# Separate last-sequence attention schedule, with scores alternating between two PSUM bank pairs

A Trainium2 kernel in raw Bass, reviewed for correctness before it was run.

## The reference

~~~python
import numpy as np
import jax
import jax.numpy as jnp
def _softmax(x, axis=-1):
    return jax.nn.softmax(x, axis=axis)
def _gelu(x):
    return jax.nn.gelu(x, approximate=True)
def _silu(x):
    return jax.nn.silu(x)
def _sigmoid(x):
    return jax.nn.sigmoid(x)
def _layernorm(x, axis=-1, eps=1e-05):
    m = jnp.mean(x, axis=axis, keepdims=True)
    v = jnp.var(x, axis=axis, keepdims=True)
    return (x - m) / jnp.sqrt(v + eps)
def _scatter_add(tgt, idx, src, axis=0):
    return tgt.at[idx].add(src)
def _segment_sum(src, seg, n):
    return jax.ops.segment_sum(src, seg, n)
kernel_name = 'mk_macaron_d1_jaxref_r8_d13f30'
def setup_inputs(seed: int=0):
    np.random.seed(seed)
    _w = jnp.asarray
    def _L0_attn_setup():
        import jax, jax.numpy as jnp
        import numpy as np
        from jax import lax
        BLOCK_LEN = 128
        NEG_INF = -1000000000.0
        key = jax.random.key(seed)
        ks = jax.random.split(key, 8)
        N, L, Dm = (2, 1024, 512)
        W, H, dh = (128, 16, 64)
        s = lambda fan: 1.0 / np.sqrt(fan)
        return {'inputs': jax.random.normal(ks[0], (N, L, Dm), jnp.float32), 'conv_w': jax.random.normal(ks[1], (3, Dm, 3 * W), jnp.float32) * s(3 * Dm), 'conv_b': jnp.zeros((3 * W,), jnp.float32), 'wq': jax.random.normal(ks[2], (W, H, dh), jnp.float32) * s(W), 'bq': jnp.zeros((H, dh), jnp.float32), 'wk': jax.random.normal(ks[3], (W, H, dh), jnp.float32) * s(W), 'bk': jnp.zeros((H, dh), jnp.float32), 'wv': jax.random.normal(ks[4], (W, H, dh), jnp.float32) * s(W), 'bv': jnp.zeros((H, dh), jnp.float32), 'wo': jax.random.normal(ks[5], (H, dh, W), jnp.float32) * s(H * dh), 'bo': jnp.zeros((W,), jnp.float32), 'proj_w': jax.random.normal(ks[6], (W, Dm), jnp.float32) * s(W), 'proj_b': jnp.zeros((Dm,), jnp.float32)}
    _L0_attn_in = _L0_attn_setup()
    def _L0_ffn_setup():
        import jax, jax.numpy as jnp
        import numpy as np
        HID, INTER = (512, 1792)
        B, S = (2, 256)
        def _binary_diff_weight(w, base):
            d = w - base
            coeff = jnp.mean(jnp.abs(d))
            return base + coeff * jnp.sign(d)
        key = jax.random.key(seed)
        ks = jax.random.split(key, 7)
        return {'hidden_states': jax.random.normal(ks[0], (B, S, HID), dtype=jnp.float32), 'w1': jax.random.normal(ks[1], (INTER, HID), dtype=jnp.float32) * 0.02, 'mean_w1': jax.random.normal(ks[2], (INTER, HID), dtype=jnp.float32) * 0.02, 'w2': jax.random.normal(ks[3], (HID, INTER), dtype=jnp.float32) * 0.02, 'mean_w2': jax.random.normal(ks[4], (HID, INTER), dtype=jnp.float32) * 0.02, 'w3': jax.random.normal(ks[5], (INTER, HID), dtype=jnp.float32) * 0.02, 'mean_w3': jax.random.normal(ks[6], (INTER, HID), dtype=jnp.float32) * 0.02}
    _L0_ffn_in = _L0_ffn_setup()
    _d = {'L0_attn_inputs': _L0_attn_in['inputs'], 'L0_attn_conv_w': _L0_attn_in['conv_w'], 'L0_attn_conv_b': _L0_attn_in['conv_b'], 'L0_attn_wq': _L0_attn_in['wq'], 'L0_attn_bq': _L0_attn_in['bq'], 'L0_attn_wk': _L0_attn_in['wk'], 'L0_attn_bk': _L0_attn_in['bk'], 'L0_attn_wv': _L0_attn_in['wv'], 'L0_attn_bv': _L0_attn_in['bv'], 'L0_attn_wo': _L0_attn_in['wo'], 'L0_attn_bo': _L0_attn_in['bo'], 'L0_attn_proj_w': _L0_attn_in['proj_w'], 'L0_attn_proj_b': _L0_attn_in['proj_b'], 'L0_ffn_w1': _L0_ffn_in['w1'], 'L0_ffn_mean_w1': _L0_ffn_in['mean_w1'], 'L0_ffn_w2': _L0_ffn_in['w2'], 'L0_ffn_mean_w2': _L0_ffn_in['mean_w2'], 'L0_ffn_w3': _L0_ffn_in['w3'], 'L0_ffn_mean_w3': _L0_ffn_in['mean_w3']}
    _x0 = _d['L0_attn_inputs']
    _d['L0_attn_inputs'] = jax.random.normal(jax.random.fold_in(jax.random.key(seed), 1), (4, 256, 512), dtype=_x0.dtype)
    del _x0
    return _d
def reference(L0_attn_inputs, L0_attn_conv_w, L0_attn_conv_b, L0_attn_wq, L0_attn_bq, L0_attn_wk, L0_attn_bk, L0_attn_wv, L0_attn_bv, L0_attn_wo, L0_attn_bo, L0_attn_proj_w, L0_attn_proj_b, L0_ffn_w1, L0_ffn_mean_w1, L0_ffn_w2, L0_ffn_mean_w2, L0_ffn_w3, L0_ffn_mean_w3):
    def _L0_attn_ref(inputs, conv_w, conv_b, wq, bq, wk, bk, wv, bv, wo, bo, proj_w, proj_b):
        import jax, jax.numpy as jnp
        import numpy as np
        from jax import lax
        BLOCK_LEN = 128
        NEG_INF = -1000000000.0
        N, L, Dm = inputs.shape
        x = lax.conv_general_dilated(inputs, conv_w, window_strides=(1,), padding='SAME', dimension_numbers=('NWC', 'WIO', 'NWC')) + conv_b
        q, k, v = jnp.split(x, 3, axis=-1)
        W_ = q.shape[-1]
        nb = L // BLOCK_LEN
        q = q.reshape(N * nb, BLOCK_LEN, W_)
        k = k.reshape(N * nb, BLOCK_LEN, W_)
        v = v.reshape(N * nb, BLOCK_LEN, W_)
        dh = wq.shape[-1]
        qh = jnp.einsum('btd,dhe->bthe', q, wq) + bq
        kh = jnp.einsum('btd,dhe->bthe', k, wk) + bk
        vh = jnp.einsum('btd,dhe->bthe', v, wv) + bv
        scale = 1.0 / jnp.sqrt(jnp.asarray(dh, qh.dtype))
        scores = jnp.einsum('bqhe,bkhe->bhqk', qh * scale, kh)
        causal = jnp.tril(jnp.ones((BLOCK_LEN, BLOCK_LEN), bool))
        scores = jnp.where(causal, scores, NEG_INF)
        p = jax.nn.softmax(scores, axis=-1)
        o = jnp.einsum('bhqk,bkhe->bqhe', p, vh)
        o = jnp.einsum('bqhe,hed->bqd', o, wo) + bo
        o = o.reshape(N, L, W_)
        return o @ proj_w + proj_b
    def _L0_ffn_ref(hidden_states, w1, mean_w1, w2, mean_w2, w3, mean_w3):
        import jax, jax.numpy as jnp
        import numpy as np
        HID, INTER = (512, 1792)
        B, S = (2, 256)
        def _binary_diff_weight(w, base):
            d = w - base
            coeff = jnp.mean(jnp.abs(d))
            return base + coeff * jnp.sign(d)
        W1 = _binary_diff_weight(w1, mean_w1)
        W2 = _binary_diff_weight(w2, mean_w2)
        W3 = _binary_diff_weight(w3, mean_w3)
        gate = jnp.einsum('bsh,ih->bsi', hidden_states, W1)
        up = jnp.einsum('bsh,ih->bsi', hidden_states, W3)
        h = jax.nn.silu(gate) * up
        return jnp.einsum('bsi,hi->bsh', h, W2)
    x = L0_attn_inputs
    x = x + 0.5 * _L0_ffn_ref(_layernorm(x, axis=-1), L0_ffn_w1, L0_ffn_mean_w1, L0_ffn_w2, L0_ffn_mean_w2, L0_ffn_w3, L0_ffn_mean_w3)
    x = x + _L0_attn_ref(_layernorm(x, axis=-1), L0_attn_conv_w, L0_attn_conv_b, L0_attn_wq, L0_attn_bq, L0_attn_wk, L0_attn_bk, L0_attn_wv, L0_attn_bv, L0_attn_wo, L0_attn_bo, L0_attn_proj_w, L0_attn_proj_b)
    x = x + 0.5 * _L0_ffn_ref(_layernorm(x, axis=-1), L0_ffn_w1, L0_ffn_mean_w1, L0_ffn_w2, L0_ffn_mean_w2, L0_ffn_w3, L0_ffn_mean_w3)
    return x
_drawn_inputs = setup_inputs
def setup_inputs(seed=0):
    import zlib
    import numpy as np
    out = dict(_drawn_inputs(seed))
    spreads = {'L0_attn_conv_b': (0.0, 0.1),
     'L0_attn_bq': (0.0, 0.411),
     'L0_attn_bk': (0.0, 0.8),
     'L0_attn_bv': (0.0, 0.1),
     'L0_attn_bo': (0.0, 0.1),
     'L0_attn_proj_b': (0.0, 0.1)}
    factors = {}
    for name, (base, spread) in spreads.items():
        noise = np.random.default_rng([zlib.crc32(name.encode()), seed]).standard_normal(out[name].shape)
        drawn = base * np.exp(spread * noise) if base else spread * noise
        out[name] = jnp.asarray(drawn.astype(out[name].dtype))
    for name, factor in factors.items():
        out[name] = (out[name] * factor).astype(out[name].dtype)
    return out
~~~

## The kernel before

This version passed the check below.

Parts that the change does not touch are left out, as marked.

~~~python
from contextlib import ExitStack
import concourse.bass as bass
from concourse import mybir
F32 = mybir.dt.float32
F32R = mybir.dt.float32r
I32 = mybir.dt.int32
I8 = mybir.dt.int8
ALU = mybir.AluOpType
ACT = mybir.ActivationFunctionType
AX_X = mybir.AxisListType.X
P = 128
BANK = 512
TOK = 1024
DM = 512
INTER = 1792
SEQS = 4
SEQ = TOK // SEQS
HALF = 512
KT = DM // P
NT = INTER // P
HT = HALF // P
W = 128
HEADS = 16
DH = 64
HD = HEADS * DH
BLK = 128
TAPS = 3
NEG = -1e30
EPS = 1e-5
RSQRT_MAGIC = float(0x5F3759DF)
RING = 4
CH1 = NT // 2
DIFF_DVE = (5, 6)
PREFETCH = 2
SCALE = DH ** -0.5
CONV_OUT = 3 * W
AW = TAPS * KT * CONV_OUT // BANK + 2 * HD // BANK
ST = SEQ // P
MT = HD // P
GH = 8
UNITS = ST * HEADS // GH
B_CONV, B_Q, B_K, B_V, B_O = 0, 3, 3 + MT, 3 + 2 * MT, 3 + 3 * MT
TURNED = 2
CONV = (2, 5, 8)
F_CV = CONV[2]
HEADS_IN = {3: (0, 0), 4: (0, 2), 6: (1, 0), 7: (1, 2), 9: (0, 4), 10: (0, 6), 11: (1, 4), 12: (1, 6)}
KEYS_OF = {m: f for f, (keys, m) in HEADS_IN.items() if keys}
F_V, FRONT = 13, 14
def at_least(eng, sem, value):
    if not (isinstance(value, int) and value <= 0):
        eng.wait_ge(sem, value)
def macaron(nc, x_in, w_in, base_in, attw_in, bias_in, projb_in, scratch, out):
    with ExitStack() as ctx:
        def at(name, shape, offset, dt=F32):
            return nc.alloc_sbuf_tensor_at(name, [P] + shape, dt, offset=offset)
        def sem(name):
            return ctx.enter_context(nc.semaphore(name))
        COMMON = 640
# ... lines 59 to 84 left out
        WTS = o + 53248
# ... lines 86 to 128 left out
        xs = at("xs", [ST, DM], R3 + 57344)
        def columns(part, first, n):
            return part[:, :, :].rearrange("p c n -> p (c n)")[:, first:first + n]
        def conv_w(part, tap, k, m):
            return columns(part, (tap * KT + k) * CONV_OUT + m * W, W)
        K_COL = TAPS * KT * CONV_OUT
        Q_COL = K_COL + HD
        bank = [ctx.enter_context(nc.psum_tensor(f"bank{i}", [P, BANK], F32)) for i in range(8)]
# ... lines 137 to 206 left out
        y_hi = sem("y_hi")
        y_lo = sem("y_lo")
        out_done = sem("out_done")
        x_attended = sem("x_attended")
        def chunk_slot(k):
            return k % RING, k // RING + 1
        def pool_diffs(k):
            return k + 1 - sum(1 for c in DIFF_DVE if c < k)
        def ring_steps(eng, body):
            for t in range(4):
# ... lines 217 to 220 left out
            for t in range(NT - 2, NT):
                body(t, t, 0)
        def tile_of(m, i):
            return wts[:, m, bass.ds(i, 1), :].rearrange("p a n -> p (a n)")
        def small_chunk(m, tt, j):
            k = CH1 + (m - 1) * NT + tt
            return k % RING, j + (k // RING + 1)
        def before(m):
            return CH1 + (m - 1) * NT
        head_rows = [slice(0, DH), slice(DH, P)]
        def key_place(parts, m, rows):
            return parts[m // 4][rows, m % 4, :, rows.start // DH, :]
        def m_place(part, q):
            group = part[:, GH * (q // 2):GH * (q // 2 + 1), :].rearrange("p (k e) n -> p k e n", e=2)
            return group[:, :, q % 2, :]
        def split_of(f):
            return f + 1 if f < F_CV else f
        block = ctx.enter_context(nc.Block())
        @block.sync
        def _(sp):
            def load_chunk1(k):
                at_least(sp, abs_done, k - RING + 1)
                at_least(sp, sign_done, k - RING + 1)
                slot, _ = chunk_slot(k)
                sp.dma_start(raw[:, slot, :], w_in[:, 1024 * k:1024 * (k + 1)]).then_inc(raw_loaded[slot], 16)
                sp.dma_start(wts[:, 0, 2 * k:2 * k + 2, :].rearrange("p t n -> p (t n)"),
                             base_in[:, 1024 * k:1024 * (k + 1)]).then_inc(raw_loaded[slot], 16)
            def load_small_chunk(m, t, tt, j):
                if m == 1:
                    at_least(sp, abs_done, t + (before(m) - RING + 1))
                at_least(sp, sign_done, t + (before(m) - RING + 1))
                slot, _ = small_chunk(m, tt, j)
                cols = bass.ds(t * 512 + m * NT * 512, 512)
                sp.dma_start(raw[:, slot, 0:512], w_in[:, cols]).then_inc(raw_loaded[slot], 16)
                sp.dma_start(tile_of(m, t), base_in[:, cols]).then_inc(raw_loaded[slot], 16)
            def load_attw_chunk(c, slot):
                at_least(sp, aw_hi, c - 1)
                at_least(sp, aw_lo, c - 1)
                sp.dma_start(aw_raw[:, slot, :], attw_in[:, bass.ds(c * BANK, BANK)]).then_inc(aw_loaded[slot], 16)
            def load_attw(c0, c1, first):
                if first:
                    sp.wait_ge(sign_done, before(3))
# ... lines 263 to 306 left out
        def _(pool):
# ... lines 308 to 314 left out
            pool.affine_select(out=mask_f[:, :, :], in_=mask_f[:, :, :], compare_op=ALU.is_ge, fill=NEG,
                               base=0, pattern=[[0, 4], [-1, BLK]], channel_multiplier=1).then_inc(mask_ready, 1)
            for k in range(CH1):
                if k not in DIFF_DVE:
# ... lines 319 to 332 left out
            for part in (kT_h[0], kT_l[0], kT_h[1], kT_l[1]):
                for e in range(2):
                    rows = slice(e * DH, (e + 1) * DH)
                    pool.memset(part[rows, :, :, 1 - e, :].bitcast(F32), 0.0).then_inc(zeros_ready, 1)
            pool.wait_ge(zeros_ready, 8)
            pool.wait_ge(small_loaded, 32)
# ... lines 339 to 344 left out
        def _(act):
# ... lines 346 to 353 left out
            def small_sign(m, t, tt, j):
# ... lines 355 to 359 left out
                ins.then_inc(sign_done, 1)
            def xT_high(p, first=0, last=KT):
                for k in range(first, last):
                    act.wait_ge(xT_done, KT * p + k + 1)
# ... lines 364 to 373 left out
            def w13_high(i, base, b):
                at_least(act, up_done, i + (base - NT - 1))
                act.activation(w13_h[:, b, :, :], wts[:, 0:2, bass.ds(i, 1), :].rearrange("p a b n -> p a (b n)"),
                               ACT.Copy).then_inc(w13_hi, 1)
            def w2_high(i, base, b, first):
                if first:
                    act.wait_ge(w2_formed, i + 1)
                at_least(act, down_done, i + (base - 1))
                act.activation(w2_h[:, b, :], tile_of(2, i), ACT.Copy).then_inc(w2_hi, 1)
            def hid_high(i, base, b, first):
                act.wait_ge(hid_ready, i + (base + 1))
                at_least(act, down_done, i + (base - 1))
# ... lines 386 to 453 left out
            passes(1, False)
            def high(out, in_, bias_column=None):
                if bias_column is None:
                    return act.activation(out, in_, ACT.Copy)
                return act.activation(out, in_, ACT.Identity, bias=bias_column)
            def front(n, f):
                act.wait_ge(front_done, n * FRONT + (f + 1))
                src = ps_front[f % 3]
                if f < TURNED:
                    ins = high(xp_h[:, 2 * f:2 * f + 2, 1:SEQ + 1], src[:, :].rearrange("p (k n) -> p k n", k=2))
# ... lines 464 to 466 left out
                elif f in HEADS_IN:
                    keys, m0 = HEADS_IN[f]
                    for t in range(2):
                        m, cols = m0 + t, slice(t * SEQ, (t + 1) * SEQ)
                        if not keys:
                            ins = high(qT_h[:, m, :], src[:, cols], bias[:, B_Q + m:B_Q + m + 1])
                        else:
                            for rows in head_rows:
                                ins = high(key_place(kT_h, m, rows), src[rows, cols].rearrange("p (b n) -> p b n", b=ST),
                                           bias[rows, B_K + m:B_K + m + 1])
                else:
                    ins = high(vt_h[:, :, :].rearrange("p b n -> p (b n)"), src[:, 0:SEQ])
                ins.then_inc(front_hi, 1)
            def exps(s, u):
                act.wait_ge(max_ready, s * UNITS + (u + 1))
                for e in range(2):
                    for k in range(4):
                        h = 4 * e + k
                        ins = act.activation(probs[:, u % 2, h * BLK:(h + 1) * BLK],
                                             ps_score[e][:, k * BLK:(k + 1) * BLK], ACT.Exp,
                                             bias=neg_max[:, u % 2, h:h + 1], scale=SCALE,
                                             accum_out=row_sum[:, u % 2, h:h + 1])
                    ins.then_inc(exp_done, 1)
            def probs_high(s, u):
                for e in range(2):
                    act.wait_ge(turn_done, s * 2 * UNITS + (2 * u + e + 1))
                    high(pT_h[:, e, :], ps_turn[e][:, :]).then_inc(turn_hi, 1)
            def z_high(s, u):
                for e in range(2):
                    act.wait_ge(z_done, s * 2 * UNITS + (2 * u + e + 1))
                    high(zT_h[:, e, :, u % ST, :], ps_turn[e][:, :].rearrange("p (k n) -> p k n", k=4)).then_inc(z_hi, 1)
            def y_high(s):
                act.wait_ge(y_done, s + 1)
                high(yT_h[:, :], ps_y[:, 0:SEQ], out_bias[:, :]).then_inc(y_hi, 1)
            def attend(s, n, after):
                def fronts(first, last):
                    if n is not None:
                        for f in range(first, last):
                            if f != F_CV:
                                front(n, f)
                exps(s, 0)
                fronts(2, 3)
                probs_high(s, 0)
                exps(s, 1)
                fronts(3, 5)
                z_high(s, 0)
                fronts(5, 7)
                probs_high(s, 1)
                exps(s, 2)
                z_high(s, 1)
                fronts(7, 8)
                exps(s, 3)
                probs_high(s, 2)
                fronts(9, 10)
                z_high(s, 2)
                if n is None:
                    xT_high(2, 0, KT - 1)
                fronts(10, 12)
                probs_high(s, 3)
                fronts(12, 13)
                z_high(s, 3)
                y_high(s)
                fronts(F_V, FRONT)
                if after is not None:
                    for f in range(TURNED):
                        front(after, f)
            act.wait_ge(w_saved, 16 * NT)
            act.wait_ge(w2_lo, 2 * NT)
            act.wait_ge(small_loaded, 32)
            for f in range(TURNED):
                front(0, f)
            for q in range(4):
                act.wait_ge(m_done, q + 1)
                high(m_place(m_h, q), ps_m[q][:, :].rearrange("p (k n) -> p k n", k=4)).then_inc(m_hi, 1)
            act.wait_ge(down_done, 2 * NT)
            act.wait_ge(aw_loaded[AW % 2], 16 * (AW // 2 + 1))
            high(pw_h[:, :], aw_raw[:, AW % 2, :]).then_inc(aw_hi, 1)
            for f in range(TURNED, FRONT):
                if f != F_CV:
                    front(0, f)
            for f in range(TURNED):
                front(1, f)
            act.wait_ge(bias_ready, 1)
            with act.Fori(0, SEQS - 2) as s:
                attend(s, s + 1, s + 2)
            attend(SEQS - 2, SEQS - 1, None)
            attend(SEQS - 1, None, None)
            act.wait_ge(w_loaded[0], 16)
            w13_high(0, 2 * NT, 0)
            xT_high(2, KT - 1)
            act.wait_ge(x_attended, 2 * HT)
            w2_high(0, 2 * NT, 0, False)
            act.wait_ge(w_loaded[1], 16)
            w13_high(1, 2 * NT, 1)
            passes(2, True)
            passes(3, False)
        @block.vector
        def _(dve):
            chain = [0]
# ... lines 566 to 573 left out
            def norm_stats(p):
# ... lines 575 to 582 left out
                for _ in range(3):
                    link(dve.scalar_tensor_tensor(out=w, in0=r, scalar=-0.5, in1=r, op0=ALU.mult, op1=ALU.mult))
                    link(dve.tensor_tensor(w, w, v, ALU.mult))
                    link(dve.scalar_tensor_tensor(out=r, in0=w, scalar=1.5, in1=r, op0=ALU.add, op1=ALU.mult))
            def normalise(p, first=0, last=HT):
                for t in range(first, last):
                    i = HT * p % (2 * HT) + t
                    ins = dve.tensor_scalar(xn[p][:, t, :], x[:, i, :], mv[:, i, 0:1], rstd[:, i:i + 1],
                                            ALU.subtract, ALU.mult)
                if last == HT:
                    ins.then_inc(xn_ready, 1)
            def xT_low(p, first=0, last=KT):
                for k in range(first, last):
                    dve.wait_ge(xT_hi, KT * p + k + 1)
# ... lines 597 to 609 left out
            def small_sum(t, tt, j):
                dve.wait_ge(diff_done, t + (before(1) - len(DIFF_DVE) + 1))
                dve.tensor_reduce(abs_sum[:, 1, bass.ds(t, 1)], raw[:, small_chunk(1, tt, j)[0], 0:512],
                                  AX_X, ALU.add, apply_absolute_value=True).then_inc(abs_done, 1)
            def form(m, i, done):
                dve.scalar_tensor_tensor(out=tile_of(m, i), in0=sgn[:, m, bass.ds(i, 1), :].rearrange("p a n -> p (a n)"),
                                         scalar=coeff[:, m:m + 1], in1=tile_of(m, i), op0=ALU.mult,
                                         op1=ALU.add).then_inc(done, 1)
            def early_low(m, t, tt):
# ... lines 619 to 621 left out
                dve.tensor_tensor(w13_l[:, n % 2, n // 2 % 2, :], tile_of(m, t),
                                  w13_h[:, n % 2, n // 2 % 2, :].bitcast(F32), ALU.subtract).then_inc(w13_lo, 1)
            def w13_low(i, base, b):
                dve.wait_ge(w13_hi, i + (base + NT + 1))
                dve.tensor_tensor(w13_l[:, b, :, :], wts[:, 0:2, bass.ds(i, 1), :].rearrange("p a b n -> p a (b n)"),
# ... lines 627 to 647 left out
            def attw_low(c, slot):
                dve.wait_ge(aw_hi, c + 1)
                high, low = (v[:, bass.ds(c, 1), :].rearrange("p a n -> p (a n)") for v in (aw_h, aw_l))
                dve.tensor_tensor(low, aw_raw[:, slot, :], high.bitcast(F32), ALU.subtract).then_inc(aw_lo, 1)
            def low(out, in_, high, bias_column=None):
                if bias_column is None:
                    return dve.tensor_tensor(out, in_, high.bitcast(F32), ALU.subtract)
                return dve.scalar_tensor_tensor(out=out, in0=in_, scalar=bias_column, in1=high.bitcast(F32),
                                                op0=ALU.add, op1=ALU.subtract)
            def sequence_norm(n):
# ... lines 658 to 662 left out
                ins.then_inc(xs_ready, 1)
            def front(n, f):
                if f == F_CV:
                    dve.wait_ge(front_done, n * FRONT + (f + 1))
                else:
                    dve.wait_ge(front_hi, n * (FRONT - 1) + split_of(f))
                src = ps_front[f % 3]
                if f < TURNED:
                    ins = low(xp_l[:, 2 * f:2 * f + 2, 1:SEQ + 1], src[:, :].rearrange("p (k n) -> p k n", k=2),
                              xp_h[:, 2 * f:2 * f + 2, 1:SEQ + 1])
                elif f == F_CV:
                    ins = dve.tensor_scalar(cv[:, :], src[:, 0:SEQ], bias[:, B_CONV + 2:B_CONV + 3], None, ALU.add)
                elif f in CONV:
                    m = CONV.index(f)
                    ins = low(cT_l[:, m, :], src[:, 0:SEQ], cT_h[:, m, :], bias[:, B_CONV + m:B_CONV + m + 1])
                elif f in HEADS_IN:
                    keys, m0 = HEADS_IN[f]
                    for t in range(2):
                        m, cols = m0 + t, slice(t * SEQ, (t + 1) * SEQ)
                        if not keys:
                            ins = low(qT_l[:, m, :], src[:, cols], qT_h[:, m, :], bias[:, B_Q + m:B_Q + m + 1])
                        else:
                            for rows in head_rows:
                                ins = low(key_place(kT_l, m, rows), src[rows, cols].rearrange("p (b n) -> p b n", b=ST),
                                          key_place(kT_h, m, rows), bias[rows, B_K + m:B_K + m + 1])
                else:
                    ins = low(vt_l[:, :, :].rearrange("p b n -> p (b n)"), src[:, 0:SEQ],
                              vt_h[:, :, :].rearrange("p b n -> p (b n)"))
                ins.then_inc(front_lo, 1)
            def maxima(s, u):
                for e in range(2):
                    dve.wait_ge(score_done, s * 2 * UNITS + (2 * u + e + 1))
                    ins = dve.tensor_reduce(row_max[:, u % 2, 4 * e:4 * e + 4],
                                            ps_score[e][:, :].rearrange("p (k n) -> p k n", k=4), AX_X, ALU.max)
                ins.then_inc(max_found, 1)
                dve.wait_ge(max_found, s * UNITS + (u + 1))
                dve.tensor_scalar(neg_max[:, u % 2, :], row_max[:, u % 2, :], -SCALE, None,
                                  ALU.mult).then_inc(max_ready, 1)
            def probabilities(s, u):
                dve.wait_ge(exp_done, s * 2 * UNITS + (2 * u + 2))
                dve.reciprocal(inv_sum[:, u % 2, :], row_sum[:, u % 2, :]).then_inc(sum_inverted, 1)
                dve.wait_ge(sum_inverted, s * UNITS + (u + 1))
                p = probs[:, u % 2, :].rearrange("p (h n) -> p h n", h=GH)
                dve.tensor_tensor(p, p, inv_sum[:, u % 2, :].unsqueeze(2).broadcast_to([P, GH, BLK]),
                                  ALU.mult).then_inc(norm_done, 1)
            def probs_low(s, u):
                for e in range(2):
                    dve.wait_ge(turn_hi, s * 2 * UNITS + (2 * u + e + 1))
                    low(pT_l[:, e, :], ps_turn[e][:, :], pT_h[:, e, :]).then_inc(turn_lo, 1)
            def z_low(s, u):
                for e in range(2):
                    dve.wait_ge(z_hi, s * 2 * UNITS + (2 * u + e + 1))
                    low(zT_l[:, e, :, u % ST, :], ps_turn[e][:, :].rearrange("p (k n) -> p k n", k=4),
                        zT_h[:, e, :, u % ST, :]).then_inc(z_lo, 1)
            def y_low(s):
                dve.wait_ge(y_hi, s + 1)
                low(yT_l[:, :], ps_y[:, 0:SEQ], yT_h[:, :], out_bias[:, :]).then_inc(y_lo, 1)
            def output(s):
                dve.wait_ge(x_biased, s * ST + ST)
                for b in range(ST):
                    dve.wait_ge(out_done, s * ST + (b + 1))
                    tile = x[:, bass.ds(s * ST + b, 1), :].rearrange("p a n -> p (a n)")
                    dve.tensor_tensor(tile, ps_turn[b][:, :], tile, ALU.add).then_inc(x_attended, 1)
            def attend(s, n, after):
                def fronts(first, last):
                    if n is not None:
                        for f in range(first, last):
                            front(n, f)
                norm_ahead = n is not None and after is None
                if norm_ahead:
                    dve.wait_ge(x_attended, HT)
                    norm_sums(0)
                probabilities(s, 0)
                fronts(2, 3)
                maxima(s, 1)
                probs_low(s, 0)
                if norm_ahead:
                    norm_stats(0)
                probabilities(s, 1)
                fronts(3, 5)
                z_low(s, 0)
                fronts(5, 6)
                maxima(s, 2)
                fronts(6, 7)
                probs_low(s, 1)
                probabilities(s, 2)
                maxima(s, 3)
                z_low(s, 1)
                fronts(7, 9)
                probabilities(s, 3)
                probs_low(s, 2)
                fronts(9, 10)
                z_low(s, 2)
                fronts(10, 11)
                probs_low(s, 3)
                if n is None:
                    xT_low(2, 0, KT - 1)
                fronts(11, 12)
                z_low(s, 3)
                fronts(12, 13)
                if after is not None:
                    sequence_norm(after)
                if norm_ahead:
                    normalise(2)
                y_low(s)
                fronts(F_V, FRONT)
                if n is not None:
                    maxima(n, 0)
                if after is not None:
                    for f in range(TURNED):
                        front(after, f)
                if n is None:
                    w13_low(0, 2 * NT, 0)
                    xT_low(2, KT - 1)
                output(s)
            def first_front():
                dve.wait_ge(w_saved, 16 * NT)
                for part in (xp_h, xp_l):
                    for column in (0, SEQ + 1):
                        dve.memset(part[:, :, column:column + 1].bitcast(F32), 0.0)
                for f in range(TURNED):
                    front(0, f)
                for q in range(4):
                    dve.wait_ge(m_hi, q + 1)
                    low(m_place(m_l, q), ps_m[q][:, :].rearrange("p (k n) -> p k n", k=4),
                        m_place(m_h, q)).then_inc(m_lo, 1)
            def step(i, base, b, split=True):
                if base == NT:
                    attw_low(i - 1, 1 - b)
                if split:
                    w13_low(i, base, b)
                hidden(i - 1, base, 1 - b)
                w2_low(i, base, b)
# ... lines 796 to 833 left out
            def total(m, n):
                dve.tensor_reduce(abs_tot[:, m:m + 1], abs_sum[:, m, 0:n], AX_X, ALU.add).then_inc(tot_ready, 1)
            def mean(m):
                dve.wait_ge(tot_sum, m + 1)
# ... lines 838 to 890 left out
            normalise(1, HT // 2, HT)
            w13_low(0, NT, 0)
            next_half(1)
            update_x(0)
# ... lines 895 to 899 left out
            norm_sums(1)
            front(0, 2)
            sequence_norm(1)
            for f in range(CONV[0] + 1, CONV[1] + 1):
                front(0, f)
            dve.wait_ge(bias_sum, 1)
            dve.tensor_tensor(out_bias[:, :], ps_turn[0][:, 0:1], bias[:, B_O:B_O + 1], ALU.add).then_inc(bias_ready, 1)
            norm_stats(1)
            for f in range(CONV[1] + 1, FRONT):
                front(0, f)
            for f in range(TURNED):
                front(1, f)
            maxima(0, 0)
            with dve.Fori(0, SEQS - 2) as s:
                attend(s, s + 1, s + 2)
            attend(SEQS - 2, SEQS - 1, None)
            attend(SEQS - 1, None, None)
            w2_low(0, 2 * NT, 0)
            w13_low(1, 2 * NT, 1)
            passes(2, True)
            passes(3, False)
        @block.tensor
        def _(pe):
            def product3(out, lhs, rhs, start, stop):
                pe.matmul(out, lhs[0], rhs[0], start=start, stop=False)
                pe.matmul(out, lhs[0], rhs[1], start=False, stop=False)
                return pe.matmul(out, lhs[1], rhs[0], start=False, stop=stop)
            def transpose_x(p):
                pe.wait_ge(xn_ready, p + 1)
                if p % 2:
                    pe.wait_ge(silu_done, NT * p)
                    pe.wait_ge(hid_ready, NT * p)
                turn_x(p, 0, KT)
            def turn_x(p, first, last_k):
                for k in range(first, last_k):
                    for t in range(HT):
                        last = pe.transpose(ps_xT[k][:, t * P:(t + 1) * P], xn[p][:, t, k * P:(k + 1) * P],
                                            ident[:, :])
                    last.then_inc(xT_done, 1)
            def width_product(out, b, m):
                for k in range(KT):
                    last = product3(out, [w[:, b, m, k * P:(k + 1) * P] for w in (w13_h, w13_l)],
                                    [v[:, k, :] for v in (xT_h, xT_l)], k == 0, k == KT - 1)
                return last
            def early_product(m, t, tt):
                n = m * NT + tt
# ... lines 946 to 999 left out
            def turn_tokens(n):
                pe.wait_ge(xs_ready, n + 1)
                for f in range(TURNED):
# ... lines 1003 to 1007 left out
                    last.then_inc(front_done, 1)
            def conv(n, m, first=0, last=KT):
                f = CONV[m]
                dst = front_bank(n, f) if first == 0 else ps_front[f % 3]
                for k in range(first, last):
                    if m == 0:
                        pe.wait_ge(front_lo, n * FRONT + (k // 2 + 1))
                    for tap in range(TAPS):
                        ins = product3(dst[:, 0:SEQ], [conv_w(w, tap, k, m) for w in (aw_h, aw_l)],
                                       [v[:, k, tap:tap + SEQ] for v in (xp_h, xp_l)],
                                       k == 0 and tap == 0, k == KT - 1 and tap == TAPS - 1)
                if last == KT:
                    ins.then_inc(front_done, 1)
            def heads_of(n, f):
                c, m0 = HEADS_IN[f]
                col = (Q_COL, K_COL)[c]
                pe.wait_ge(front_lo, n * FRONT + (CONV[c] + 1))
                dst = front_bank(n, f)
                for e in range(2):
                    m = m0 + e
                    last = product3(dst[:, e * SEQ:(e + 1) * SEQ], [columns(w, col + m * P, P) for w in (aw_h, aw_l)],
                                    [v[:, c, :] for v in (cT_h, cT_l)], True, True)
                last.then_inc(front_done, 1)
            def turn_values(n):
                pe.wait_ge(front_lo, n * FRONT + (F_CV + 1))
                dst = front_bank(n, F_V)
                for b in range(ST):
                    last = pe.transpose(dst[:, b * BLK:(b + 1) * BLK], cv[:, b * BLK:(b + 1) * BLK], ident[:, :])
                last.then_inc(front_done, 1)
            def scores(s, u, banks=(0, 1)):
                g, b = u // ST, u % ST
                for i in banks:
                    dst = ps_score[i]
                    pe.wait_ge(front_lo, s * FRONT + (KEYS_OF[4 * g + 2 * i] + 1))
                    at_least(pe, exp_done, s * 2 * UNITS + (2 * u + i - 1))
                    pe.matmul(dst[:, :], ident_r[:, :], mask_r[:, :, :].rearrange("p a n -> p (a n)"),
                              start=True, stop=False)
                    for t in range(2):
                        last = product3(dst[:, 2 * t * BLK:2 * (t + 1) * BLK],
                                        [v[:, 4 * g + 2 * i + t, b * BLK:(b + 1) * BLK] for v in (qT_h, qT_l)],
                                        [v[g][:, 2 * i + t, b, :, :].rearrange("p e n -> p (e n)") for v in (kT_h, kT_l)],
                                        False, t == 1)
                    last.then_inc(score_done, 1)
            def turn_probs(s, u):
                pe.wait_ge(norm_done, s * UNITS + (u + 1))
                for e in range(2):
                    if u:
                        pe.wait_ge(z_lo, s * 2 * UNITS + (2 * u + e - 1))
                    for k in range(4):
                        last = pe.transpose(ps_turn[e][:, k * BLK:(k + 1) * BLK],
                                            probs[:, u % 2, (4 * e + k) * BLK:(4 * e + k + 1) * BLK], ident[:, :])
                    last.then_inc(turn_done, 1)
            def attended(s, u):
                if u == 0:
                    pe.wait_ge(front_lo, s * FRONT + FRONT)
                for e in range(2):
                    pe.wait_ge(turn_lo, s * 2 * UNITS + (2 * u + e + 1))
                    product3(ps_turn[e][:, :], [v[:, u % ST, :] for v in (vt_h, vt_l)],
                             [v[:, e, :] for v in (pT_h, pT_l)], True, True).then_inc(z_done, 1)
            def group_output(s, g):
                for e in range(2):
                    pe.wait_ge(z_lo, s * 2 * UNITS + (4 * g + 3 + e))
                    for k in range(4):
                        h = GH * g + 4 * e + k
                        last = product3(ps_y[:, 0:SEQ], [v[:, h, :] for v in (m_h, m_l)],
                                        [v[:, e, k, :, :].rearrange("p b n -> p (b n)") for v in (zT_h, zT_l)],
                                        h == 0, h == HEADS - 1)
                if g:
                    last.then_inc(y_done, 1)
            def project(s):
                pe.wait_ge(y_lo, s + 1)
                for b in range(ST):
                    product3(ps_turn[b][:, :], [v[:, b * BLK:(b + 1) * BLK] for v in (yT_h, yT_l)],
                             [v[:, :] for v in (pw_h, pw_l)], True, True).then_inc(out_done, 1)
            def attend(s, n, after):
                ahead = n is not None
                def heads(*fills):
                    if ahead:
                        for f in fills:
                            heads_of(n, f)
                def conv_part(*part):
                    if ahead:
                        conv(n, *part)
                def turn_half(first, last):
                    if not ahead:
                        turn_x(2, first, last)
                conv_part(0)
                if not ahead:
                    pe.wait_ge(xn_ready, 3)
                    pe.wait_ge(front_lo, SEQS * FRONT)
                turn_half(0, 2)
                scores(s, 1)
                turn_probs(s, 0)
                heads(3, 4)
                conv_part(1, 0, KT // 2)
                attended(s, 0)
                conv_part(1, KT // 2, KT)
                scores(s, 2)
                heads(6, 7)
                turn_probs(s, 1)
                conv_part(2, 0, KT // 2)
                attended(s, 1)
                scores(s, 3)
                conv_part(2, KT // 2, KT)
                turn_probs(s, 2)
                heads(9)
                group_output(s, 0)
                attended(s, 2)
                heads(10, 11)
                turn_half(2, KT - 1)
                turn_probs(s, 3)
                heads(12)
                if ahead:
                    scores(n, 0, (0,))
                attended(s, 3)
                if ahead:
                    scores(n, 0, (1,))
                group_output(s, 1)
                if ahead:
                    turn_values(n)
                if after is not None:
                    turn_tokens(after)
                if not ahead:
                    pe.wait_ge(y_lo, s + 1)
                turn_half(KT - 1, KT)
                project(s)
            def first_front():
                pe.wait_ge(silu_done, 2 * NT)
                turn_tokens(0)
                pe.wait_ge(hid_ready, 2 * NT)
                for q in range(4):
                    g, rows = q // 2, head_rows[q % 2]
                    pe.wait_ge(mraw_loaded[g], 16)
                    at_least(pe, m_lo, q - 1)
                    for k in range(4):
                        cols = slice(k * W, (k + 1) * W)
                        last = pe.matmul(ps_m[q][:, cols], mraw[g][rows, 0, cols], mraw[g][rows, 1, cols],
# ... lines 1145 to 1159 left out
            pe.wait_ge(m_lo, 4)
            conv(0, 0)
            heads_of(0, 3)
            heads_of(0, 4)
            conv(0, 1)
            pe.wait_ge(small_loaded, 32)
            pe.wait_ge(x_updated, 2 * HT)
# ... lines 1167 to 1169 left out
            last.then_inc(bias_sum, 1)
            heads_of(0, 6)
            heads_of(0, 7)
            conv(0, 2)
            for f in range(9, 13):
                heads_of(0, f)
            pe.wait_ge(consts_r, 2)
            pe.wait_ge(aw_lo, AW + 1)
            pe.wait_ge(bias_ready, 1)
            pe.wait_ge(zeros_ready, 8)
            scores(0, 0)
            turn_values(0)
            turn_tokens(1)
            with pe.Fori(0, SEQS - 2) as s:
                attend(s, s + 1, s + 2)
            attend(SEQS - 2, SEQS - 1, None)
            attend(SEQS - 1, None, None)
            passes(2, True)
            passes(3, False)
def kernel(**inputs):
    import numpy as _np
    import concourse.bacc as _bacc
    from concourse.bass_utils import run_bass_kernel_spmd as _run
    a = {n[3:]: _np.asarray(v) for n, v in inputs.items()}
    def inner_cols(w):
        return w.reshape(NT, P, KT, P).transpose(3, 0, 2, 1).reshape(P, NT, DM)
    def inner_rows(w):
        return w.reshape(DM, NT, P).transpose(2, 1, 0)
    def columns(v):
        return v.reshape(-1, P).T
    wv = a["attn_wv"].transpose(1, 2, 0).reshape(2, MT // 2, P, W)
    wo = a["attn_wo"].reshape(2, MT // 2, P, W)
# ... lines 1202 to 1216 left out
    args = [nc.dram_tensor(n, v.shape, F32, kind="ExternalInput").ap() for n, v in arrays.items()]
    scratch = nc.dram_tensor("formed_weights", (P, NT * 3 * DM), F32, kind="Internal").ap()
    out = nc.dram_tensor("out", (TOK, DM), F32, kind="ExternalOutput").ap()
# ... lines 1220 to 1223 left out
~~~

## The change

The last sequence has no following sequence whose front work could fill the gaps, so it gets its own `attend_last` schedule on the tensor, vector and scalar engines. The front banks are free by then, so odd units of that sequence put their scores into `ps_front[0]` and `ps_front[1]`. The tensor engine can then run two score units ahead instead of waiting for the previous unit's exponentials. The first three transposes of the next feed-forward pass now all stand behind the last score unit, and the generic `attend` loses its branches for a missing next sequence.

~~~diff
--- before.py
+++ after.py
@@ -229,8 +229,10 @@
             return CH1 + (m - 1) * NT
         head_rows = [slice(0, DH), slice(DH, P)]
         def key_place(parts, m, rows):
             return parts[m // 4][rows, m % 4, :, rows.start // DH, :]
+        def score_bank(s, u, i):
+            return ps_front[i] if isinstance(s, int) and s == SEQS - 1 and u % 2 else ps_score[i]
         def m_place(part, q):
             group = part[:, GH * (q // 2):GH * (q // 2 + 1), :].rearrange("p (k e) n -> p k e n", e=2)
             return group[:, :, q % 2, :]
         def split_of(f):
@@ -482,9 +484,9 @@
                 for e in range(2):
                     for k in range(4):
                         h = 4 * e + k
                         ins = act.activation(probs[:, u % 2, h * BLK:(h + 1) * BLK],
-                                             ps_score[e][:, k * BLK:(k + 1) * BLK], ACT.Exp,
+                                             score_bank(s, u, e)[:, k * BLK:(k + 1) * BLK], ACT.Exp,
                                              bias=neg_max[:, u % 2, h:h + 1], scale=SCALE,
                                              accum_out=row_sum[:, u % 2, h:h + 1])
                     ins.then_inc(exp_done, 1)
             def probs_high(s, u):
@@ -499,12 +501,11 @@
                 act.wait_ge(y_done, s + 1)
                 high(yT_h[:, :], ps_y[:, 0:SEQ], out_bias[:, :]).then_inc(y_hi, 1)
             def attend(s, n, after):
                 def fronts(first, last):
-                    if n is not None:
-                        for f in range(first, last):
-                            if f != F_CV:
-                                front(n, f)
+                    for f in range(first, last):
+                        if f != F_CV:
+                            front(n, f)
                 exps(s, 0)
                 fronts(2, 3)
                 probs_high(s, 0)
                 exps(s, 1)
@@ -518,10 +519,8 @@
                 exps(s, 3)
                 probs_high(s, 2)
                 fronts(9, 10)
                 z_high(s, 2)
-                if n is None:
-                    xT_high(2, 0, KT - 1)
                 fronts(10, 12)
                 probs_high(s, 3)
                 fronts(12, 13)
                 z_high(s, 3)
@@ -529,8 +528,23 @@
                 fronts(F_V, FRONT)
                 if after is not None:
                     for f in range(TURNED):
                         front(after, f)
+            def attend_last(s):
+                exps(s, 0)
+                exps(s, 1)
+                probs_high(s, 0)
+                exps(s, 2)
+                z_high(s, 0)
+                probs_high(s, 1)
+                exps(s, 3)
+                z_high(s, 1)
+                probs_high(s, 2)
+                z_high(s, 2)
+                probs_high(s, 3)
+                xT_high(2, 0, KT - 1)
+                z_high(s, 3)
+                y_high(s)
             act.wait_ge(w_saved, 16 * NT)
             act.wait_ge(w2_lo, 2 * NT)
             act.wait_ge(small_loaded, 32)
             for f in range(TURNED):
@@ -549,9 +563,9 @@
             act.wait_ge(bias_ready, 1)
             with act.Fori(0, SEQS - 2) as s:
                 attend(s, s + 1, s + 2)
             attend(SEQS - 2, SEQS - 1, None)
-            attend(SEQS - 1, None, None)
+            attend_last(SEQS - 1)
             act.wait_ge(w_loaded[0], 16)
             w13_high(0, 2 * NT, 0)
             xT_high(2, KT - 1)
             act.wait_ge(x_attended, 2 * HT)
@@ -692,9 +706,9 @@
             def maxima(s, u):
                 for e in range(2):
                     dve.wait_ge(score_done, s * 2 * UNITS + (2 * u + e + 1))
                     ins = dve.tensor_reduce(row_max[:, u % 2, 4 * e:4 * e + 4],
-                                            ps_score[e][:, :].rearrange("p (k n) -> p k n", k=4), AX_X, ALU.max)
+                                            score_bank(s, u, e)[:, :].rearrange("p (k n) -> p k n", k=4), AX_X, ALU.max)
                 ins.then_inc(max_found, 1)
                 dve.wait_ge(max_found, s * UNITS + (u + 1))
                 dve.tensor_scalar(neg_max[:, u % 2, :], row_max[:, u % 2, :], -SCALE, None,
                                   ALU.mult).then_inc(max_ready, 1)
@@ -724,12 +738,11 @@
                     tile = x[:, bass.ds(s * ST + b, 1), :].rearrange("p a n -> p (a n)")
                     dve.tensor_tensor(tile, ps_turn[b][:, :], tile, ALU.add).then_inc(x_attended, 1)
             def attend(s, n, after):
                 def fronts(first, last):
-                    if n is not None:
-                        for f in range(first, last):
-                            front(n, f)
-                norm_ahead = n is not None and after is None
+                    for f in range(first, last):
+                        front(n, f)
+                norm_ahead = after is None
                 if norm_ahead:
                     dve.wait_ge(x_attended, HT)
                     norm_sums(0)
                 probabilities(s, 0)
@@ -754,10 +767,8 @@
                 fronts(9, 10)
                 z_low(s, 2)
                 fronts(10, 11)
                 probs_low(s, 3)
-                if n is None:
-                    xT_low(2, 0, KT - 1)
                 fronts(11, 12)
                 z_low(s, 3)
                 fronts(12, 13)
                 if after is not None:
@@ -765,16 +776,33 @@
                 if norm_ahead:
                     normalise(2)
                 y_low(s)
                 fronts(F_V, FRONT)
-                if n is not None:
-                    maxima(n, 0)
+                maxima(n, 0)
                 if after is not None:
                     for f in range(TURNED):
                         front(after, f)
-                if n is None:
-                    w13_low(0, 2 * NT, 0)
-                    xT_low(2, KT - 1)
+                output(s)
+            def attend_last(s):
+                probabilities(s, 0)
+                maxima(s, 1)
+                maxima(s, 2)
+                probs_low(s, 0)
+                probabilities(s, 1)
+                z_low(s, 0)
+                maxima(s, 3)
+                probs_low(s, 1)
+                probabilities(s, 2)
+                z_low(s, 1)
+                probs_low(s, 2)
+                probabilities(s, 3)
+                z_low(s, 2)
+                probs_low(s, 3)
+                xT_low(2, 0, KT - 1)
+                z_low(s, 3)
+                y_low(s)
+                w13_low(0, 2 * NT, 0)
+                xT_low(2, KT - 1)
                 output(s)
             def first_front():
                 dve.wait_ge(w_saved, 16 * NT)
                 for part in (xp_h, xp_l):
@@ -912,9 +940,9 @@
             maxima(0, 0)
             with dve.Fori(0, SEQS - 2) as s:
                 attend(s, s + 1, s + 2)
             attend(SEQS - 2, SEQS - 1, None)
-            attend(SEQS - 1, None, None)
+            attend_last(SEQS - 1)
             w2_low(0, 2 * NT, 0)
             w13_low(1, 2 * NT, 1)
             passes(2, True)
             passes(3, False)
@@ -1036,11 +1064,13 @@
                 last.then_inc(front_done, 1)
             def scores(s, u, banks=(0, 1)):
                 g, b = u // ST, u % ST
                 for i in banks:
-                    dst = ps_score[i]
+                    dst = score_bank(s, u, i)
                     pe.wait_ge(front_lo, s * FRONT + (KEYS_OF[4 * g + 2 * i] + 1))
-                    at_least(pe, exp_done, s * 2 * UNITS + (2 * u + i - 1))
+                    back = 2 if dst is not ps_score[i] or (isinstance(s, int) and s == SEQS - 1 and u) else 1
+                    if u != 1 or back == 1:
+                        at_least(pe, exp_done, s * 2 * UNITS + (2 * (u - back) + i + 1))
                     pe.matmul(dst[:, :], ident_r[:, :], mask_r[:, :, :].rearrange("p a n -> p (a n)"),
                               start=True, stop=False)
                     for t in range(2):
                         last = product3(dst[:, 2 * t * BLK:2 * (t + 1) * BLK],
@@ -1079,58 +1109,60 @@
                 for b in range(ST):
                     product3(ps_turn[b][:, :], [v[:, b * BLK:(b + 1) * BLK] for v in (yT_h, yT_l)],
                              [v[:, :] for v in (pw_h, pw_l)], True, True).then_inc(out_done, 1)
             def attend(s, n, after):
-                ahead = n is not None
                 def heads(*fills):
-                    if ahead:
-                        for f in fills:
-                            heads_of(n, f)
-                def conv_part(*part):
-                    if ahead:
-                        conv(n, *part)
-                def turn_half(first, last):
-                    if not ahead:
-                        turn_x(2, first, last)
-                conv_part(0)
-                if not ahead:
-                    pe.wait_ge(xn_ready, 3)
-                    pe.wait_ge(front_lo, SEQS * FRONT)
-                turn_half(0, 2)
+                    for f in fills:
+                        heads_of(n, f)
+                conv(n, 0)
                 scores(s, 1)
                 turn_probs(s, 0)
                 heads(3, 4)
-                conv_part(1, 0, KT // 2)
+                conv(n, 1, 0, KT // 2)
                 attended(s, 0)
-                conv_part(1, KT // 2, KT)
+                conv(n, 1, KT // 2, KT)
                 scores(s, 2)
                 heads(6, 7)
                 turn_probs(s, 1)
-                conv_part(2, 0, KT // 2)
+                conv(n, 2, 0, KT // 2)
                 attended(s, 1)
                 scores(s, 3)
-                conv_part(2, KT // 2, KT)
+                conv(n, 2, KT // 2, KT)
                 turn_probs(s, 2)
                 heads(9)
                 group_output(s, 0)
                 attended(s, 2)
                 heads(10, 11)
-                turn_half(2, KT - 1)
                 turn_probs(s, 3)
                 heads(12)
-                if ahead:
-                    scores(n, 0, (0,))
+                scores(n, 0, (0,))
                 attended(s, 3)
-                if ahead:
-                    scores(n, 0, (1,))
+                scores(n, 0, (1,))
                 group_output(s, 1)
-                if ahead:
-                    turn_values(n)
+                turn_values(n)
                 if after is not None:
                     turn_tokens(after)
-                if not ahead:
-                    pe.wait_ge(y_lo, s + 1)
-                turn_half(KT - 1, KT)
+                project(s)
+            def attend_last(s):
+                pe.wait_ge(front_lo, SEQS * FRONT)
+                scores(s, 1)
+                scores(s, 2)
+                turn_probs(s, 0)
+                attended(s, 0)
+                turn_probs(s, 1)
+                scores(s, 3)
+                attended(s, 1)
+                turn_probs(s, 2)
+                group_output(s, 0)
+                attended(s, 2)
+                turn_probs(s, 3)
+                pe.wait_ge(xn_ready, 3)
+                pe.wait_ge(exp_done, SEQS * 2 * UNITS)
+                turn_x(2, 0, KT - 1)
+                attended(s, 3)
+                group_output(s, 1)
+                pe.wait_ge(y_lo, s + 1)
+                turn_x(2, KT - 1, KT)
                 project(s)
             def first_front():
                 pe.wait_ge(silu_done, 2 * NT)
                 turn_tokens(0)
@@ -1182,9 +1214,9 @@
             turn_tokens(1)
             with pe.Fori(0, SEQS - 2) as s:
                 attend(s, s + 1, s + 2)
             attend(SEQS - 2, SEQS - 1, None)
-            attend(SEQS - 1, None, None)
+            attend_last(SEQS - 1)
             passes(2, True)
             passes(3, False)
 def kernel(**inputs):
     import numpy as _np
~~~

## The check

The check is the build for the chip, then a run in the instruction-level simulator with its race detector on. The run must end, and the outputs must be finite and agree with the reference within bounds. The ways it can end:

A. it passes
B. a data race: two accesses to the same memory (SBUF, PSUM or DRAM) that nothing orders, a PSUM bank conflict among them
C. a semaphore race: a wait that different increments can meet, or an increment or clear that is not ordered with a wait and can change what the wait sees
D. deadlock or hang: instructions wait on each other for ever, whether the build finds the cycle, the simulator stops, or the run times out
E. NaN or inf turns up in an output or on the way
F. wrong values: finite, but they differ from the reference by more than the check allows
G. a read of memory that was never written or still holds another tile's data, or an access out of bounds
H. the build refuses the kernel: no space, an operand or instruction that the hardware rules do not allow, or a check of the builder such as low-precision accumulation
I. the chip stops the program with an error

## The review, before the run

Numbers used: UNITS = 4, FRONT = 14, and the last sequence is s = 3. Its `exp_done` and `score_done` values therefore run from 25 to 32, and `norm_done` and `max_ready` from 13 to 16.

**Bank choice.** `score_bank` leaves `ps_score` only for a Python int s equal to 3 and odd u. A loop's s is not an int. `scores(n, 0, ...)`, `exps(s, 0)` and `maxima(n, 0)` use u = 0, so the handover from `attend(2, 3, None)` agrees on all three engines. Producer and both readers call the same function.

**Front banks becoming score banks.** `pe.wait_ge(front_lo, SEQS * FRONT)` waits for 56, the vector engine's last front read. Each vector `front` with a scalar-engine half first waits for `front_hi`, so the scalar engine's reads are covered too. This closes u = 1, where the `exp_done` wait is skipped.

**Score reuse.**
- For u = 2, `back` is 2 and the wait is 24 + i + 1, which is unit 0's read of `ps_score[i]`.
- For u = 3 the wait is 27 + i, which is unit 1's read of `ps_front[i]`.
- For u = 0 it is 23 + i, as before.
- The vector engine's reduction is ordered through `max_ready` before the exponentials, so `exp_done` covers both readers. The Trainium skill's PSUM page says that even two readers on one bank and quadrant collide. Here `maxima` and `exps` of one unit are serialised.

**Front banks becoming transpose banks.** The definition of `ps_xT` is not shown. The old schedule wrote `ps_xT[0]` and `ps_xT[1]` before `scores(s, 1)`, so they cannot be `ps_score` banks. The new `pe.wait_ge(exp_done, SEQS * 2 * UNITS)` waits for 32. That frees all four score banks, whichever of them k = 0..2 uses. The k = 3 transpose still follows `y_lo`.

**Two-deep SBUF buffers.**
- `maxima(3,2)` rewrites `neg_max[:, 0]` after `probabilities(3,0)` has waited for `exp_done` 26. `maxima(3,3)` follows `probabilities(3,1)` in the same way.
- `row_sum[:, 0]` is rewritten by `exps(3,2)` after `max_ready` 15, which comes after the reciprocal that read it. Unit 3 is the same.
- `probs[:, 0]` is rewritten by `exps(3,2)` after `probs_high(3,0)` has seen both `turn_done` counts. `exps(3,3)` follows `probs_high(3,1)`.

**Single-deep buffers.** `turn_probs(u)` always follows `attended(u-1)` on the tensor engine, so `pT_h` and `pT_l` are safe. `ps_turn` is guarded by `z_lo`. `group_output(s, 0)` still precedes `attended(s, 2)`, so `zT` of units 0 and 1 is read before it is overwritten. `turn_probs(3,0)` waits for `norm_done` 13, which follows `output(2)` on the vector engine.

**Deadlock.** The three orders were walked together:
- E0, P0, S1, M1 and S2, M2 proceed.
- T0, PH0, PL0, A0, E2, ZH0, ZL0 follow.
- T1 comes next, then S3, M3, E3.
- `maxima(s, 3)` sits after `z_low(s, 0)`, which T1 needs before S3.
- `z_low(s, 1)` needs E3 and A1, and both are already available.
- `xT_high` sits before `z_high(s, 3)`, matching `turn_x` before `attended(s, 3)`. The vector engine has the same order.

No cycle remains, and every total is unchanged.

**xT buffers.** The scalar engine's `xT_high(2, 0, KT - 1)` now comes after `probs_high(s, 3)`, which is later than before. `xT_low` keeps its place. Any aliasing that was safe before stays safe.

**Build and numerics.** All names are in scope, every bank is [P, 512] F32, and the arithmetic and accumulation order are unchanged.

**Least trusted place.** It is the `back` logic in `scores`, together with the unseen bank lists. `dst is not ps_score[i]` relies on stable list elements. The DMA waits left out of the listing could also depend on an order that moved: `probabilities(3,3)` now follows `probs_low(3,2)`. The visible consumers, `turn_probs(3,3)` and the `exp_done` wait, do not depend on the old order.

Chances: A 0.89, B 0.04, C 0.01, D 0.02, E 0.005, F 0.02, G 0.005, H 0.01, I 0.
Forecast: A

## The result

The version passed the check.

## Which parts matter

Each of these was run through the same check:

- the change without its part at lines 1040 to 1104 (from `dst = ps_score[i]`) of the kernel before: gave wrong values ("output 0 (4, 256, 512): relative error 9.081e-02 (under 2e-2 is asked for); farthest at (3, 128, 75): -1.8634470701217651 for 1.168042540550232")

## Why

**The writer and both readers agree on the bank.** `score_bank` returns `ps_front[i]` only for a Python int `s` equal to 3 and an odd `u`. `scores`, `maxima` and `exps` all call it.

The run with the part from `dst = ps_score[i]` left out decides this point. In that run `scores` again writes `ps_score[i]`, while `maxima` and `exps` read `ps_front[i]` for units 1 and 3 of the last sequence. The left-out part also reaches into the tensor engine's `attend`. There it only brings back branches that do nothing while a next sequence exists.

The result was a finite relative error of 9.081e-02, farthest at (3, 128, 75). With `g, b = u // ST, u % ST`, odd units are block 1, which is tokens 128 to 255 of sequence 3. The index lies exactly there. By `src = ps_front[f % 3]`, bank 0 last took fill 12 and bank 1 last took fill 13, whose 256 columns leave fill 10 in the rest of the bank. The readers thus met old key, query and value data, which is written and ordered. That fits wrong values with neither a race nor NaN.

**The score banks are free before each write.** The last sequence adds 24 to `exp_done`.
- Unit 2 waits for 25 + i, which is unit 0's exponentials on the same bank.
- Unit 3 waits for 27 + i, which is unit 1's.
- Unit 1 skips this wait, because `pe.wait_ge(front_lo, SEQS * FRONT)` waits for 56, the last front read.
- Everywhere else `back` is 1 and the formula equals the old one.

Using `back = 2` for the earlier sequences would let a unit overwrite `ps_score` before the preceding unit's exponentials had read it (not run).

**The transposes do not overwrite live scores.** `turn_x(2, 0, KT - 1)` now stands after `turn_probs(s, 3)`. That call waits for `norm_done` 16. The vector engine reaches 16 only after `probabilities(s, 3)` has waited for `exp_done` 32. The explicit `pe.wait_ge(exp_done, SEQS * 2 * UNITS)` therefore repeats an order that already holds at this place. Directly after `scores(s, 3)` no other wait would give that order (not run).

**The engine orders fit together.** The vector engine runs `maxima(s, 2)` before `probs_low(s, 0)`. The tensor engine must therefore issue `scores(s, 2)` before `attended(s, 0)`, and it does.

With those two swapped, the tensor engine would stop in `attended(s, 0)` on `turn_lo`. The vector engine would stop earlier in its own code, in `maxima(s, 2)` on `score_done`. Each would wait for the other (not run). `scores(s, 3)` before `attended(s, 1)`, against `maxima(s, 3)` before `probs_low(s, 1)`, is the same pairing one unit later.

**The pairs of SBUF slots hold.** `exps(s, 2)` rewrites `probs[:, 0]` only after `probs_high(s, 0)` has waited for both `turn_done` counts, so the transposes have read the slot. `exps(s, 3)` follows `probs_high(s, 1)` in the same way.

**What is not settled.** The definitions of `ps_xT`, `ps_front` and `ps_score` are not printed, so which banks the transposes share is inferred. No run removes the `front_lo` wait, the `exp_done` wait or a schedule position on its own. No timing is shown, so any gain in speed is open.

## On a chip

No run on a chip is shown. The PSUM page of the Trainium skill says that two engines on one bank and quadrant at once raise an error and mostly give wrong data, so a clean chip run rests, among others, on the `front_lo`, `exp_done`, `max_ready` and `norm_done` waits holding under the chip's own timing. By the code they do not depend on timing.

## The review in hindsight

The forecast was right. The deciding step was "Producer and both readers call the same function." The left-out run confirms that this binding carries the result: once the writer alone goes back to `ps_score`, the output is wrong in block 1 of sequence 3. The counts in the review, 25 + i for unit 2 and 27 + i for unit 3, also stand.

One point can be added. The review says of the wait for `exp_done` 32 "That frees all four score banks", which is true. `turn_probs(s, 3)`, just above it, already waits for `norm_done` 16, and that implies the same 32. Tracing `norm_done` back to `probabilities` would have shown it.

The deadlock walk lists an order that works. It says why `scores(s, 3)` may stand where it does, but it does not name the constraint `scores(s, 2)` before `attended(s, 0)`.

## What to carry to other kernels

When a change sends a buffer's data to another bank under a condition, list every writer and reader and check that each applies the same condition. A writer that stays behind can leave the readers with old but written and ordered data, and here that showed only as wrong values. Then recompute the reuse wait for the new distance between two uses of one bank. Map the reported error index back to the unit of work, because here it lay in the block of the affected units.
